# Macaron block: routed experts, chunked recurrent attention with MLP, routed experts

A Trainium2 kernel in Tile, and a series of changes to it. Each change is traced through the code, then its result is given.

`first_norm` normalises the input and forms router logits, and `route` keeps up to `CAP` = 1280 tokens for each of eight experts. For each expert, `experts` builds bf16 one-hot tiles `bb` and `oa` on VectorE and sums 64 matmuls into `pi` to recover token indices and weights. GpSimd then gathers ten blocks of 128 rows, which TensorE transposes and VectorE copies into `xT`. Three column blocks of at most 512 pass through the gate and up matmuls, Silu, a product and the down matmul, and GpSimd scatter-adds the rows into `acc`; `attention` runs between the two expert layers. Recorded tile accesses order the engines, with two slots per tag in `ep`, four in `gp`, and eight PSUM banks shared by `pg`, `pu`, `po`, `pi` and `tpx`.

## The inputs

The reference program's inputs, by name, type and shape:

~~~text
L0_attn_x: float32 [4, 2048, 256]
L0_attn_ln1_w: float32 [256]
L0_attn_qw: float32 [256, 256]
L0_attn_kw: float32 [256, 256]
L0_attn_vw: float32 [256, 256]
L0_attn_bw: float32 [256, 8]
L0_attn_aw: float32 [256, 8]
L0_attn_A_log: float32 [8]
L0_attn_dt_bias: float32 [8]
L0_attn_gw: float32 [256, 256]
L0_attn_onorm_w: float32 [32]
L0_attn_ow: float32 [256, 256]
L0_attn_ln2_w: float32 [256]
L0_attn_fcw: float32 [256, 1024]
L0_attn_pw: float32 [1024, 256]
L0_ffn_router_w: float32 [8, 256]
L0_ffn_wg: float32 [8, 256, 1024]
L0_ffn_wu: float32 [8, 256, 1024]
L0_ffn_wd: float32 [8, 1024, 256]
~~~

## The kernel

This version passes the check below. Parts that the changes do not touch are left out, as marked.

~~~python
from contextlib import ExitStack
import numpy as np
import concourse.bass as bass
import concourse.tile as tile
from concourse import mybir
from concourse._compat import with_exitstack
F32 = mybir.dt.float32
BF16 = mybir.dt.bfloat16
I32 = mybir.dt.int32
AF = mybir.ActivationFunctionType
ALU = mybir.AluOpType
AX = mybir.AxisListType
PSUM = bass.MemoryType.PSUM
DRAM = bass.MemoryType.DRAM
P = 128
B = 4
C = 32
GC = 4
D = 256
H = 8
HD = 32
E = 8
FF = 1024
LN_EPS = 1e-5
RMS_EPS = 1e-6
RSQRT_MAGIC = float(0x5F3759DF)
_COLS = {}
_W = 0
for _n, _w in (
    ("ident", P), ("blk", P), ("after", P), ("upto", P), ("prior", P), ("mle", C), ("eye", C), ("rev8", E),
    ("before", P), ("iota", P), ("below", C),
):
    _COLS[_n] = (_W, _W + _w)
    _W += _w
_KEPT = _COLS["before"][0]
_PLACE = _W
_PLACES = 64
_FIND = _W + 4 * _PLACES
_STEPS = 60
_FINDS = 2 * P + E + _STEPS
def constants():
    p = np.arange(P)
    b, t = p // C, p % C
    same = b[:, None] == b[None, :]
    c = {
        "ident": np.eye(P),
        "blk": same,
        "before": same & (t[:, None] < t[None, :]),
        "after": same & (t[:, None] > t[None, :]),
# ... lines 50 to 57 left out
    out = np.zeros((P, _FIND + _FINDS), np.float32)
    for n, (lo, hi) in _COLS.items():
        out[:, lo:hi] = c[n]
    ch = np.arange(_PLACES)[None, :]
# ... lines 62 to 66 left out
    steps = [k << b for b in range(28, -1, -2) for k in range(4)]
    find = (
        p[:, None] // k == p[None, :] // k, p[:, None] < p[None, :], p[:, None] == k * np.arange(E),
        np.broadcast_to(np.array(steps, np.int32).view(np.float32), (P, _STEPS)),
    )
    out[:, _FIND:] = np.concatenate(find, axis=1)
    return out
def bc(ap, axes, shape):
    for a in axes:
        ap = ap.unsqueeze(a)
    return ap.to_broadcast(list(shape))
@with_exitstack
def macaron_kernel(
    ctx: ExitStack,
    tc: tile.TileContext,
    x, ln1_w, qw, kw, vw, bw, aw, A_log, dt_bias, gw, onorm_w, ow, ln2_w, fcw, pw,
    router_w, wg, wu, wd, consts, out,
):
    nc = tc.nc
    T = x.shape[1]
    NCH = T // C
    NG = NCH // GC
    N = B * T
    CAP = max(1, int(1.25 * N / E))
    NT = -(-CAP // P)
    HC = NCH // 2
    assert NT * P == CAP and NCH == _PLACES
    xf, outf = (a.rearrange("b t d -> (b t) d") for a in (x, out))
    cpool = ctx.enter_context(tc.tile_pool(name="consts", bufs=1))
    dram = ctx.enter_context(tc.tile_pool(name="scratch", bufs=1, space=DRAM))
    cst = cpool.tile([P, _KEPT], F32, name="cst")
    nc.sync.dma_start(out=cst, in_=consts[:, :_KEPT])
    K = {n: cst[:, lo:hi] for n, (lo, hi) in _COLS.items() if hi <= _KEPT}
    ident = K["ident"]
    before16 = cpool.tile([P, P], BF16, name="before16")
    blk16 = cpool.tile([P, P], BF16, name="blk16")
    iota16 = cpool.tile([P, P], BF16, name="iota16")
    ident16 = cpool.tile([P, P], BF16, name="ident16")
    below16 = cpool.tile([P, C], BF16, name="below16")
    with tc.tile_pool(name="cst_b", bufs=1) as bp:
        brief = bp.tile([P, _W - _KEPT], F32, name="cst_b")
        nc.sync.dma_start(out=brief, in_=consts[:, _KEPT:_W])
        for n, dst in (("before", before16), ("iota", iota16), ("below", below16)):
            nc.vector.tensor_copy(dst, brief[:, _COLS[n][0] - _KEPT : _COLS[n][1] - _KEPT])
        nc.vector.tensor_copy(blk16, K["blk"])
        nc.vector.tensor_copy(ident16, K["ident"])
    rw = cpool.tile([P, 2, E], F32, name="rw")
    with tc.tile_pool(name="rwp", bufs=1) as rp, tc.tile_pool(name="rwps", bufs=1, space=PSUM) as rps:
        rw_raw = rp.tile([E, D], F32, name="rw_raw")
        nc.sync.dma_start(out=rw_raw, in_=router_w)
        rwt = rps.tile([P, 2, E], F32, name="rwt")
        for k in range(2):
            nc.tensor.transpose(rwt[:, k, :], rw_raw[:, k * P : (k + 1) * P], ident[:E, :E])
        nc.vector.tensor_copy(rw, rwt)
    def rsqrt(pool, y, a, n, tag):
        half = pool.tile([P, n], F32, tag=f"rsq_h{tag}", name="rsq_h")
        w = pool.tile([P, n], F32, tag=f"rsq_w{tag}", name="rsq_w")
        nc.vector.tensor_scalar(y.bitcast(I32), a.bitcast(I32), -0.5, RSQRT_MAGIC, ALU.mult, ALU.add)
        nc.vector.tensor_scalar(half, a, -0.5, None, ALU.mult)
        for _ in range(3):
            nc.vector.tensor_tensor(w, y, y, ALU.mult)
            nc.vector.tensor_tensor(w, w, half, ALU.mult)
            nc.vector.scalar_tensor_tensor(y, w, 1.5, y, ALU.add, ALU.mult)
    def load_group(xt, g, rows):
        for b in range(B):
            r0 = b * T + g * GC * C
            nc.sync.dma_start(
                out=xt[b * C : (b + 1) * C, :, :],
                in_=rows[r0 : r0 + GC * C, :].rearrange("(c t) d -> t c d", t=C),
            )
    def store_group(rows, xt, g):
        for b in range(B):
            r0 = b * T + g * GC * C
            nc.sync.dma_start(
                out=rows[r0 : r0 + GC * C, :].rearrange("(c t) d -> t c d", t=C),
                in_=xt[b * C : (b + 1) * C, :, :],
            )
    def top2(pool, logits, W):
        n = logits.shape[1]
        TE = [P, n, E]
        def t(shape, name):
            return pool.tile(shape, F32, tag=f"t2_{name}", name=name)
# ... lines 149 to 157 left out
        for k in range(2):
# ... lines 159 to 164 left out
            if k == 0:
                nc.vector.scalar_tensor_tensor(pr, ohk, -2.0, pr, ALU.mult, ALU.add)
            oh.append(ohk)
            mk.append(mxk)
        den = t([P, n], "den")
        nc.vector.tensor_tensor(den, mk[0], mk[1], ALU.add)
# ... lines 171 to 176 left out
    def first_norm(brief, W, xn_d):
        MC = 8
        xc, nc_ = (a.rearrange("(p c) d -> p c d", p=P) for a in (xf, xn_d))
        logits = brief.tile([P, NCH, E], F32, name="logits")
        with tc.tile_pool(name="in", bufs=3) as ip, tc.tile_pool(name="in_t", bufs=3, space=PSUM) as tps, tc.tile_pool(
            name="in_l", bufs=2, space=PSUM
        ) as lps:
            some = [MC // 2] * 2
            c0 = 0
            for IC in some + [MC] * ((NCH - 2 * MC) // MC) + some:
                xt = ip.tile([P, MC, D], F32, name="xt_in")[:, :IC, :]
                nc.sync.dma_start(out=xt, in_=xc[:, c0 : c0 + IC, :])
                st = ip.tile([P, MC, 6], F32, name="in_st")
                mv = ip.tile([P, MC, 2], F32, name="in_mv")[:, :IC, :]
# ... lines 191 to 193 left out
                ve = ip.tile([P, MC], F32, name="in_ve")[:, :IC]
                nc.vector.tensor_scalar(ve, mv[:, :, 1], LN_EPS, None, ALU.add)
                r = ip.tile([P, MC], F32, name="in_r")[:, :IC]
                rsqrt(ip, r, ve, IC, "in")
                nm = ip.tile([P, MC], F32, name="in_nm")[:, :IC]
                nc.vector.scalar_tensor_tensor(nm, mv[:, :, 0], -1.0, r, ALU.mult, ALU.mult)
                xn = ip.tile([P, MC, D], F32, name="in_xn")[:, :IC, :]
# ... lines 201 to 210 left out
                pl = lps.tile([P, MC, E], F32, name="pl_in")[:, :IC, :]
                for c in range(0, IC, 2):
                    tp = tps.tile([P, 2, 2, P], F32, name="tp_in")
# ... lines 214 to 216 left out
                    xnT = ip.tile([P, 2, 2, P], F32, name="in_xnT")
# ... lines 218 to 229 left out
    def load_expert(wp, e):
        wg_e = wp.tile([P, 2, FF], F32, name="wg_e")
        wu_e = wp.tile([P, 2, FF], F32, name="wu_e")
        wd_e = wp.tile([P, FF // P, D], F32, name="wd_e")
        behind(nc.sync.dma_start(out=wg_e, in_=wg[e].rearrange("(k p) f -> p k f", p=P)))
        behind(nc.sync.dma_start(out=wu_e, in_=wu[e].rearrange("(k p) f -> p k f", p=P)))
        behind(nc.sync.dma_start(out=wd_e, in_=wd[e].rearrange("(k p) d -> p k d", p=P)))
        return wg_e, wu_e, wd_e
    def route(brief, m, W, wp, ready):
        aM = brief.tile([P, E, NCH], BF16, name=f"aM_{m}")
        bM = brief.tile([P, E, NCH], BF16, name=f"bM_{m}")
        wM = [brief.tile([P, E, NCH], BF16, name=f"wM{k}_{m}") for k in range(3)]
        assert NCH <= 256
        ET = [P, E, NCH]
        by_row = m == 1
        with tc.tile_pool(name=f"route{m}", bufs=1) as rp, tc.tile_pool(
            name=f"route_b{m}", bufs=2
        ) as rb, tc.tile_pool(name=f"route_ps{m}", bufs=1, space=PSUM) as ps, tc.tile_pool(
            name=f"route_pb{m}", bufs=2, space=PSUM
        ) as psb:
            find = rp.tile([P, _FINDS], F32, name="find")
            nc.sync.dma_start(out=find, in_=consts[:, _FIND:])
            expert16 = rp.tile([P, P], BF16, name="expert16")
            nc.vector.tensor_copy(expert16, find[:, :P])
            ahead16 = rp.tile([P, P], BF16, name="ahead16")
# ... lines 255 to 257 left out
            ones16 = rp.tile([P, P], BF16, name="ones16")
            nc.vector.memset(ones16, 1.0)
            on = rp.tile([P, 2, E, NCH], F32, name="on")
# ... lines 261 to 263 left out
            for k in range(3):
                nc.scalar.copy(wM[k], rest)
                if k < 2:
                    less = rp.tile(ET, F32, name=f"less{k}")
# ... lines 268 to 270 left out
            WL = rp.tile([P, N // 16], F32, name="WL")
# ... lines 272 to 276 left out
            tl = rp.tile([P, 1], I32, name="tl")
            nc.vector.memset(tl, 0)
            for n in range(_STEPS // 4):
                cand = rb.tile([P, 4], I32, tag="cand", name="cand")
# ... lines 281 to 283 left out
                cnt = rb.tile([P, 3], F32, tag="cnt", name="cnt")
                for k in range(3):
                    over = rb.tile([P, N // 16], BF16, tag="over", name="over")
# ... lines 287 to 290 left out
                cnt16 = rb.tile([P, 3], BF16, tag="cnt16", name="cnt16")
                nc.vector.tensor_scalar(cnt16, cnt, -256.0, None, ALU.add)
                pc = psb.tile([P, 3], F32, tag="pc", name="pc")
# ... lines 294 to 298 left out
                tl = rb.tile([P, 1], I32, tag="tl", name="tl")
                nc.vector.tensor_reduce(tl.bitcast(F32), cand.bitcast(F32), AX.X, ALU.max)
            PE3 = [P, 3, E]
            t3 = rp.tile(PE3, BF16, name="t3")
            tf = [rp.tile([P, E], F32, name=f"tf{k}") for k in range(2)]
# ... lines 304 to 308 left out
            p3 = psb.tile(PE3, F32, tag="pc", name="p3")
            nc.tensor.matmul(
                p3.rearrange("p k e -> p (k e)"), ones16, t3.rearrange("p k e -> p (k e)"), start=True, stop=True
            )
            thr = rp.tile([P, E], F32, name="thr")
            nc.vector.tensor_reduce(thr, p3.rearrange("p k e -> p e k"), AX.X, ALU.add)
            above = rp.tile(ET, F32, name="above")
            equal = rp.tile(ET, BF16, name="equal")
            upto = rp.tile([P, 2, E, NCH], F32, name="upto")
            eq_c = rp.tile(ET, F32, name="eq_c")
# ... lines 319 to 321 left out
            if by_row:
                nc.scalar.copy(eq_c, equal)
            else:
                pt = psb.tile(ET, F32, tag="pc", name="pt")
                nc.tensor.matmul(pt.rearrange(flat), blk16, equal.rearrange(flat), start=True, stop=True)
                nc.scalar.copy(eq_c, pt)
            nc.vector.tensor_tensor(above, W, thr_b, ALU.is_gt)
            if not by_row:
                pe = psb.tile(ET, F32, tag="pc", name="pe")
                nc.tensor.matmul(pe.rearrange(flat), before16, equal.rearrange(flat), start=True, stop=True)
            for k, x_ in enumerate((above, eq_c)):
                nc.vector.tensor_tensor_scan(
# ... lines 334 to 336 left out
            last16 = rp.tile([P, E], BF16, name="last16")
            nc.vector.tensor_copy(last16, upto[:, 0, :, NCH - 1])
            last_e = rp.tile([P, E], BF16, name="last_e")
            last = rp.tile([P, E], F32, name="last")
            po = ps.tile(PE3, F32, name="po")
            nc.tensor.matmul(po[:, 0, :], ahead16, last16, start=True, stop=True)
            nc.tensor.matmul(po[:, 1, :], ones16, last16, start=True, stop=True)
            if by_row:
                nc.vector.tensor_copy(last_e, upto[:, 1, :, NCH - 1])
                nc.tensor.matmul(po[:, 2, :], ahead16, last_e, start=True, stop=True)
            else:
                nc.vector.tensor_copy(last, upto[:, 1, :, NCH - 1])
                nc.tensor.matmul(po[:, 2, :], K["prior"], last, start=True, stop=True)
            nc.vector.tensor_tensor(eq_c, upto[:, 1], eq_c, ALU.subtract)
            if not by_row:
                nc.vector.tensor_tensor(eq_c, eq_c, pe, ALU.add)
            off = rp.tile(PE3, F32, name="off")
            nc.vector.tensor_copy(off, po)
            more = rp.tile([P, E], F32, name="more")
            nc.vector.scalar_tensor_tensor(more, off[:, 1], -float(CAP), off[:, 2], ALU.add, ALU.add)
            nc.vector.tensor_tensor(eq_c, eq_c, bc(more, [2], ET), ALU.add)
            kept = rp.tile(ET, F32, name="kept")
            nc.vector.scalar_tensor_tensor(kept, eq_c, 0.0, equal, ALU.is_lt, ALU.mult)
            nc.vector.scalar_tensor_tensor(kept, eq_c, float(CAP + 1), kept, ALU.add, ALU.mult)
            pm = rp.tile(ET, F32, name="pm")
# ... lines 362 to 364 left out
            pmi = rp.tile(ET, I32, name="pmi")
            nc.vector.tensor_scalar(pmi, pm, -1.0, None, ALU.add)
            ai = rp.tile(ET, I32, name="ai")
            nc.vector.tensor_scalar(ai, pmi, P - 1, None, ALU.bitwise_and)
            nc.vector.tensor_copy(aM, ai)
            bi = rp.tile(ET, I32, name="bi")
# ... lines 371 to 373 left out
    def places(rp, m):
        lo = _PLACE + 2 * (m - 1) * NCH
        place = rp.tile([P, 2 * NCH], F32, name="place")
        nc.sync.dma_start(out=place, in_=consts[:, lo : lo + 2 * NCH])
        place16 = rp.tile([P, 2, NCH], BF16, name="place16")
        nc.vector.tensor_copy(place16.rearrange("p a c -> p (a c)"), place)
        return place16
    def experts(m, wp, ready, place16, aM, bM, wM, xn_d, acc):
        with tc.tile_pool(name=f"ex{m}", bufs=2) as ep, tc.tile_pool(name=f"ex_g{m}", bufs=4) as gp, tc.tile_pool(
            name=f"ex_ps{m}", bufs=2, space=PSUM
        ) as ps, tc.tile_pool(name=f"ex_p1{m}", bufs=1, space=PSUM) as ps1:
            for e in range(E):
                wg_e, wu_e, wd_e = ready[e] if e < len(ready) else load_expert(wp, e)
                bb = ep.tile([P, NCH, 5, NT], BF16, name="bb")
                SH = [P, NCH, NT]
                one = ep.tile(SH, BF16, name="one")
                nc.vector.tensor_tensor(
                    one, bc(bM[:, e, :], [2], SH), bc(iota16[:, :NT], [1], SH), ALU.is_equal
                )
                for k, of in enumerate((place16[:, 0], place16[:, 1], *(w[:, e, :] for w in wM))):
                    nc.vector.tensor_tensor(bb[:, :, k, :], one, bc(of, [2], SH), ALU.mult)
                pi = ps1.tile([P, 5, NT], F32, name="pi")
                for hf in range(NCH // HC):
                    oa = ep.tile([P, HC, P], BF16, name="oa")
                    nc.vector.tensor_tensor(
                        oa, bc(aM[:, e, hf * HC : (hf + 1) * HC], [2], [P, HC, P]),
                        bc(iota16, [1], [P, HC, P]), ALU.is_equal,
                    )
                    for c in range(HC):
                        cc = hf * HC + c
                        nc.tensor.matmul(pi, oa[:, c, :], bb[:, cc, :, :], start=(cc == 0), stop=(cc == NCH - 1))
                pis = ep.tile([P, 5, NT], F32, name="pis")
                nc.vector.tensor_copy(pis, pi)
                idx = ep.tile([P, NT], I32, name="idx")
                nc.vector.scalar_tensor_tensor(idx, pis[:, 0, :], float(P), pis[:, 1, :], ALU.mult, ALU.add)
                ws = ep.tile([P, NT], F32, name="ws")
                nc.vector.tensor_tensor(ws, pis[:, 3, :], pis[:, 4, :], ALU.add)
                nc.vector.tensor_tensor(ws, ws, pis[:, 2, :], ALU.add)
                xT = ep.tile([P, 2, CAP], F32, name="xT")
                for t in range(NT):
                    xg = gp.tile([P, D], F32, name="xg")
                    nc.gpsimd.indirect_dma_start(
                        out=xg, out_offset=None, in_=xn_d[:],
                        in_offset=bass.IndirectOffsetOnAxis(ap=idx[:, t : t + 1], axis=0),
                    )
                    tp = ps1.tile([P, 2, P], F32, name="tpx")
                    for k in range(2):
                        nc.tensor.transpose(tp[:, k, :], xg[:, k * P : (k + 1) * P], ident)
                    nc.vector.tensor_copy(xT[:, :, t * P : (t + 1) * P], tp)
                for t0 in range(0, NT, 4):
                    nt = min(4, NT - t0)
                    n = nt * P
                    cols = slice(t0 * P, t0 * P + n)
                    hT = ep.tile([P, FF // P, 4 * P], F32, name="hT")
                    for f in range(FF // P):
                        fs = slice(f * P, (f + 1) * P)
                        pg = ps.tile([P, 4 * P], F32, name="pg")
                        pu = ps.tile([P, 4 * P], F32, name="pu")
                        for k in range(2):
                            nc.tensor.matmul(pg[:, :n], wg_e[:, k, fs], xT[:, k, cols], start=(k == 0), stop=(k == 1))
                        for k in range(2):
                            nc.tensor.matmul(pu[:, :n], wu_e[:, k, fs], xT[:, k, cols], start=(k == 0), stop=(k == 1))
                        sg = ep.tile([P, 4 * P], F32, name="sg")
                        nc.scalar.activation(sg[:, :n], pg[:, :n], AF.Silu)
                        nc.vector.tensor_tensor(hT[:, f, :n], sg[:, :n], pu[:, :n], ALU.mult)
                    for t in range(t0, t0 + nt):
                        po = ps.tile([P, D], F32, name="po")
                        for f in range(FF // P):
                            nc.tensor.matmul(
                                po, hT[:, f, (t - t0) * P : (t - t0 + 1) * P], wd_e[:, f, :],
                                start=(f == 0), stop=(f == FF // P - 1),
                            )
                        eo = gp.tile([P, D], F32, name="eo")
                        nc.scalar.activation(eo, po, AF.Identity, scale=ws[:, t : t + 1])
                        nc.gpsimd.indirect_dma_start(
                            out=acc[:], out_offset=bass.IndirectOffsetOnAxis(ap=idx[:, t : t + 1], axis=0),
                            in_=eo, in_offset=None, compute_op=ALU.add,
                        )
    def attention(x1_d, logits, xn_d, x2_d):
        GH = GC * H
        CH = [P, GC, H]
        CHI = [P, GC, H, C]
        HF = C // 2
        with ExitStack() as st:
            def pool(name, bufs, **kw):
                return st.enter_context(tc.tile_pool(name=f"at_{name}", bufs=bufs, **kw))
            wp, p1, p2, p3, p4 = pool("w", 1), pool("1", 1), pool("2", 2), pool("3", 3), pool("4", 4)
            p5, p6 = pool("5", 5), pool("6", 6)
            pv = pool("v", 12)
            pj = pool("pj", 2, space=PSUM)
            tpp = pool("tp", 2, space=PSUM)
            mp = pool("m", 2, space=PSUM)
            chp = pool("ch", 2, space=PSUM)
            wk = wp.tile([P, 2, 4 * D], F32, name="wk")
# ... lines 468 to 471 left out
            wba = wp.tile([P, 2, 2 * H], F32, name="wba")
            for j, w in enumerate((bw, aw)):
                nc.sync.dma_start(out=wba[:, :, j * H : (j + 1) * H], in_=w.rearrange("(k p) f -> p k f", p=P))
            wo = wp.tile([P, 2, D], F32, name="wo")
            nc.sync.dma_start(out=wo, in_=ow.rearrange("(k p) f -> p k f", p=P))
            wf = wp.tile([P, 2, FF], F32, name="wf")
            nc.sync.dma_start(out=wf, in_=fcw.rearrange("(k p) f -> p k f", p=P))
            wpj = wp.tile([P, FF // P, D], F32, name="wpj")
            nc.sync.dma_start(out=wpj, in_=pw.rearrange("(k p) d -> p k d", p=P))
            n1 = wp.tile([P, 2], F32, name="n1")
            n2 = wp.tile([P, 2], F32, name="n2")
# ... lines 483 to 485 left out
            on = wp.tile([P, 1], F32, name="on")
# ... lines 487 to 493 left out
            nA = wp.tile([P, H], F32, name="nA")
# ... lines 495 to 497 left out
            dtb = wp.tile([P, H], F32, name="dtb")
            nc.sync.dma_start(out=dtb, in_=dt_bias.partition_broadcast(P))
            def by_sequence(out, lhsT, rhs, first):
                for b in range(B):
                    q = slice(b * C, (b + 1) * C)
                    nc.tensor.matmul(
                        out[q], lhsT[q], rhs[q], start=first, stop=True, skip_group_check=True
                    )
            def newton(p, y, a, n, tag):
                w = p.tile([P, n], F32, tag=f"nw_{tag}", name="nw")
                nc.vector.tensor_scalar(y.bitcast(I32), a.bitcast(I32), -0.5, RSQRT_MAGIC, ALU.mult, ALU.add)
                for half, add in ((-3 / 16, 9 / 16), (64 / 9, -10 / 3)):
                    nc.vector.scalar_tensor_tensor(w, y, half, y, ALU.mult, ALU.mult)
                    nc.vector.tensor_tensor(w, w, a, ALU.mult)
                    nc.vector.scalar_tensor_tensor(w if add < 0 else y, w, add, w if add < 0 else y, ALU.add, ALU.mult)
                nc.vector.scalar_tensor_tensor(y, w, 5.0, y, ALU.add, ALU.mult)
            def stats(xt, c, mv):
                sx = p4.tile([P, 6], F32, tag="ln_st", name="ln_st")
                nc.vector.bn_stats(sx, xt[:, c, :])
                nc.vector.bn_aggr(mv[:, c, :], sx)
            def transposed(src, dst):
                tp = tpp.tile([P, 2, P], F32, tag="tp", name="tp")
                for k in range(2):
                    nc.tensor.transpose(tp[:, k, :], src[:, k * P : (k + 1) * P], ident)
                with urgent():
                    nc.scalar.copy(dst, tp)
            def urgent():
                return tc.high_priority(offset=2000)
            def first():
                return tc.high_priority(offset=1000)
            live = {}
            def stage_load(g):
                G = live[g] = {}
                xt = G["xt"] = p5.tile([P, GC, D], F32, tag="xt", name="xt")
                load_group(xt, g, x1_d)
                mv = G["mv"] = p6.tile([P, GC, 2], F32, tag="mv", name="mv")
                yield 0, 6
# ... lines 535 to 537 left out
                vv = p5.tile([P, 2, GC], F32, tag="vv", name="vv")
                r = G["r"] = p6.tile([P, 2, GC], F32, tag="r", name="r")
# ... lines 540 to 542 left out
                nm = G["nm"] = p6.tile([P, GC], F32, tag="nm", name="nm")
                nc.vector.scalar_tensor_tensor(nm, mv[:, :, 0], -1.0, r[:, 0, :], ALU.mult, ALU.mult)
                yield 0, 0.4, False, 1.8
            def stage_proj(g):
                G = live[g]
                xt, mv, r = G["xt"], G["mv"], G["r"]
                kq = G["kq"] = p2.tile([P, GC, 2, H, HD], F32, tag="kq", name="kq")
                ba = G["ba"] = p2.tile([P, GC, 2, H], F32, tag="ba", name="ba")
                vg = G["vg"] = []
                yield 0, 0.2
                for c in range(GC):
                    hh = p3.tile([P, D], F32, tag="hh", name="hh")
# ... lines 555 to 558 left out
                    hT = p3.tile([P, 2, P], F32, tag="hT", name="hT")
                    transposed(hh, hT)
                    yield 0.25, 0.7
                    vg.append(pv.tile([P, 2, H, HD], F32, tag="vg", name="vg"))
                    for j, dst in ((0, kq[:, c]), (1, vg[c])):
                        pp = pj.tile([P, 2 * D], F32, tag="pj", name="pp")
# ... lines 565 to 573 left out
                    pb = tpp.tile([P, 2 * H], F32, tag="tp", name="pb")
# ... lines 575 to 578 left out
            def stage_prep(g):
                G = live[g]
                kq, ba = G["kq"], G["ba"]
                be = p2.tile(CH, F32, tag="be", name="be")
                nc.scalar.activation(be, ba[:, :, 0, :], AF.Exp, scale=-1.0)
                za = p1.tile(CH, F32, tag="za", name="za")
                ea = p1.tile(CH, F32, tag="ea", name="ea")
# ... lines 586 to 593 left out
                with first():
                    sa = p1.tile(CH, F32, tag="sa", name="sa")
# ... lines 596 to 599 left out
                with first():
                    s2 = p1.tile(CH, F32, tag="s2", name="s2")
                    nc.vector.tensor_tensor(s2, sa, sa, ALU.mult)
                    qa = p1.tile(CH, F32, tag="qa", name="qa")
# ... lines 604 to 609 left out
                with first():
# ... lines 611 to 613 left out
                    gg = p1.tile(CH, F32, tag="gg", name="gg")
                    nc.vector.tensor_tensor(gg, za, bc(nA, [1], CH), ALU.mult)
                yield 0, 0.2, False, 1.4, True
                gm = p1.tile(CHI, F32, tag="gm", name="gm")
                for c in range(GC):
                    nc.gpsimd.tensor_tensor(gm[:, c], bc(gg[:, c], [2], [P, H, C]), bc(K["mle"], [1], [P, H, C]), ALU.mult)
                ss = p1.tile([P, GC, 2, H], F32, tag="ss", name="ss")
                for c in range(GC):
                    sq = p3.tile([P, 2, H, C], F32, tag="kqT", name="sq")
# ... lines 623 to 628 left out
                pe = tpp.tile([P, 2, GH], F32, tag="tp", name="pe")
# ... lines 630 to 632 left out
                eG = p2.tile([P, 2, GC, H], F32, tag="eG", name="eG")
                nc.scalar.activation(eG.rearrange("p a c h -> p a (c h)"), pe, AF.Exp)
                ed = p1.tile([P, GH, C], F32, tag="ed", name="ed")
                for i in range(2):
                    hs = slice(i * GH // 2, (i + 1) * GH // 2)
                    pd = mp.tile([P, GH // 2, C], F32, tag="m", name="pd")
# ... lines 639 to 647 left out
                rk = G["rk"] = p4.tile([P, GC, 2, H], F32, tag="rk", name="rk")
# ... lines 649 to 656 left out
                KP = G["KP"] = p2.tile([P, GC, H, 2, C], F32, tag="KP", name="KP")
                WQD = G["WQD"] = p2.tile([P, GC, H, 3, C], F32, tag="WQD", name="WQD")
                A = p1.tile([P, GC, H, C], F32, tag="A", name="A")
# ... lines 660 to 662 left out
                for c in range(GC + 1):
                    if c < GC:
                        kqT.append(p3.tile([P, 2, H, C], F32, tag="kqT", name="kqT"))
# ... lines 666 to 674 left out
                    pg = mp.tile([P, H, 2, C], F32, tag="m", name="pgk")
# ... lines 676 to 684 left out
                X = p1.tile([P, C * C], F32, tag="gm", name="X")
# ... lines 686 to 703 left out
                for j in range(1, C - 1):
                    n = C - 1 - j
                    tm = p1.tile([P, C * C // 4], F32, tag="tm", name="tm")
# ... lines 707 to 719 left out
                XT = G["XT"] = p2.tile([P, GC, H, C], F32, tag="XT", name="XT")
# ... lines 721 to 725 left out
                for c in range(GC):
                    pW = mp.tile([P, H, C], F32, tag="m", name="pW")
# ... lines 728 to 732 left out
            def stage_chain(g):
                G = live[g]
                vg, XT, WQD, KP = (G[n] for n in ("vg", "XT", "WQD", "KP"))
                HH = H // 2
                xt, r, nm = (G[n] for n in ("xt", "r", "nm"))
                O = p1.tile([P, GC, H, HD], F32, tag="O", name="O")
                os_ = p1.tile([P, GC, H], F32, tag="os", name="os_")
                for c in range(GC):
                    pc = [chp.tile([P, HH, 3, C], F32, tag="ch", name="pc") for _ in range(2)]
# ... lines 742 to 747 left out
                    for f in range(2):
                        for i in range(HH):
                            by_sequence(pc[f][:, i], live["S", f][:, i, :], WQD[:, c, f * HH + i], False)
                        Z.append(p2.tile([P, HH, C], F32, tag=f"Z{f}", name="Z"))
# ... lines 752 to 754 left out
                    for f in range(2):
                        for i in range(HH):
                            by_sequence(pc[f][:, i, 1:], Z[f][:, i, :], KP[:, c, f * HH + i], False)
                        OS = p2.tile([P, HH, 2, C], F32, tag=f"S{f}", name="OS")
# ... lines 759 to 763 left out
                    so = p2.tile([P, H, HD], F32, tag="so", name="so")
# ... lines 765 to 771 left out
                ro = p2.tile(CH, F32, tag="ro", name="ro")
# ... lines 773 to 778 left out
                x1 = G["x1"] = p2.tile([P, GC, D], F32, tag="x1", name="x1")
                sx = G["sx"] = p2.tile([P, GC], F32, tag="sx", name="sx")
                for c in range(GC):
# ... lines 782 to 784 left out
                    oT = p3.tile([P, 2, P], F32, tag="hT", name="oT")
# ... lines 786 to 790 left out
                    pp = tpp.tile([P, D], F32, tag="tp", name="ppo")
# ... lines 792 to 795 left out
                    junk = p2.tile([P, D], F32, tag="so", name="junk")
                    nc.scalar.activation(junk, x1[:, c, :], AF.Square, accum_out=sx[:, c : c + 1])
                    yield 0.86, 0.2, False, 0.42, True
            def stage_out(g):
                G = live[g]
                xt, x1, sx = (G[n] for n in ("xt", "x1", "sx"))
                nc.vector.tensor_scalar(sx, sx, 1.0 / D, RMS_EPS, ALU.mult, ALU.add)
                rx = p2.tile([P, GC], F32, tag="rx", name="rx")
# ... lines 804 to 807 left out
                mv = p2.tile([P, GC, 2], F32, tag="mv2", name="mv2")
                for c0 in range(0, GC, 2):
                    hT2 = p2.tile([P, 2, 2 * P], F32, tag="hT2", name="hT2")
                    for i in range(2):
                        c = c0 + i
                        hh = p3.tile([P, D], F32, tag="hh", name="hh2")
# ... lines 814 to 817 left out
                    mT = p1.tile([P, FF // P, 2 * P], F32, tag="mT", name="mT")
                    for f in range(0, FF // P, 2):
                        pm_ = pj.tile([P, 2, 2 * P], F32, tag="pj", name="pm_")
# ... lines 821 to 830 left out
                    for i in range(2):
                        c = c0 + i
                        py = pj.tile([P, D], F32, tag="pj", name="py")
# ... lines 834 to 845 left out
                ve = p2.tile([P, GC], F32, tag="ve", name="ve")
                nc.vector.tensor_scalar(ve, mv[:, :, 1], LN_EPS, None, ALU.add)
                r3 = p2.tile([P, GC], F32, tag="r3", name="r3")
                newton(p2, r3, ve, GC, "r")
                nm3 = p2.tile([P, GC], F32, tag="nm3", name="nm3")
                nc.vector.scalar_tensor_tensor(nm3, mv[:, :, 0], -1.0, r3, ALU.mult, ALU.mult)
                yield 0, 0.5, False, 1.6
                xn = p1.tile([P, GC, D], F32, tag="xn", name="xn")
                for c in range(GC):
# ... lines 855 to 858 left out
                    xnT = p3.tile([P, 2, P], F32, tag="hT", name="xnT")
                    transposed(xn[:, c, :], xnT)
                    yield 0.25, 0.7
                    pl = tpp.tile([P, E], F32, tag="tp", name="pl")
# ... lines 863 to 865 left out
                    yield 0.4, 0.3
                store_group(xn_d, xn, g)
                del live[g]
            plans = {}
            def weave(stages, period):
                now = since = 0.0
                small = False
                last = len(stages) - 1
                taken = set()
                def vector(t, work, urgent):
                    n, k = round(10 * work), round(10 * t)
                    while n > 0:
# ... lines 878 to 889 left out
                while done[last] < NG - 1:
                    for i, (begin, n, stage, held) in enumerate(stages):
                        g = done[i] + 1
                        if todo[i] or g == NG or (i and done[i - 1] < g):
                            continue
                        if all(done[j] >= g - b for j, b in held):
                            known = plans.get(stage)
                            todo[i] = [now, 0.0, n, stage(g), known, plans.setdefault(stage, []), 0]
                    ready = [i for i, t in enumerate(todo) if t and t[0] <= now]
                    if not ready:
                        now = min(t[0] for t in todo if t)
                        continue
                    turn = small if now - since < (1.6 if small else 2.4) else not small
                    def rank(i):
                        t = todo[i]
                        coming = t[4][t[6]] if t[4] and t[6] < len(t[4]) else (0, 0, False)
                        due = (done[i] + 1 + stages[i][0]) * period + t[1]
                        return bool(coming[0]) and 1 + (coming[2] != turn), due
                    i = min(ready, key=rank)
                    t = todo[i]
                    step = next(t[3], None)
                    if step is None:
                        todo[i] = None
                        done[i] += 1
                        continue
                    pe, wait, is_small, work, urgent = (*step, *(False, 0, False)[len(step) - 2 :])
                    step = (pe, wait + work, is_small)
                    if t[4] is None:
                        t[5].append(step)
                    t[6] += 1
                    if step[0] and is_small != small:
                        small, since = not small, now
                        now += 0.2
                    now += step[0]
                    begin = now if step[0] else t[0]
                    end = vector(begin, work, urgent)
                    t[0] = (begin if urgent is None else end) + wait
                    total = sum(x[0] + x[1] for x in t[4]) if t[4] else t[2]
                    t[1] += (step[0] + step[1]) / total * t[2]
            for f in range(2):
                live["S", f] = p2.tile([P, H // 2, 2, C], F32, tag=f"S{f}", name="S0")[:, :, 1]
# ... lines 931 to 937 left out
            )
            with tc.manual_schedule(engines={mybir.EngineType.PE}):
                weave(stages, 78)
    keep = ctx.enter_context(tc.tile_pool(name="keep", bufs=1))
    xn1 = dram.tile([N, D], F32, name="xn1")
    xn2 = dram.tile([N, D], F32, name="xn2")
    x1_d = dram.tile([N, D], F32, name="x1_d")
    wl_d = dram.tile([E, P, NCH], F32, name="wl_d")
    with tc.tile_pool(name="brief1", bufs=1) as brief:
        W = brief.tile([P, E, NCH], F32, name="W1")
        first_norm(brief, W, xn1)
        with tc.tile_pool(name="ex_w1", bufs=2) as wp, tc.tile_pool(name="place1", bufs=1) as rp:
            ready, place16 = [], places(rp, 1)
            found = route(brief, 1, W, wp, ready)
            experts(1, wp, ready, place16, *found, xn1, x1_d)
    logits2 = keep.tile([P, NCH, E], F32, name="logits2")
    attention(x1_d, logits2, xn2, outf)
    with tc.tile_pool(name="brief2", bufs=1) as brief:
        W = brief.tile([P, E, NCH], F32, name="W2")
        with tc.tile_pool(name="top2", bufs=1) as pool:
            top2(pool, logits2, W)
        with tc.tile_pool(name="ex_w2", bufs=2) as wp, tc.tile_pool(name="place2", bufs=1) as rp:
            ready, place16 = [], places(rp, 2)
            found = route(brief, 2, W, wp, ready)
            experts(2, wp, ready, place16, *found, xn2, outf)
_INS = [
# ... lines 964 to 967 left out
def kernel(**inputs):
# ... lines 969 to 973 left out
    for name, a in given:
        a = np.ascontiguousarray(a)
        arrays[f"in_{name}_dram"] = a
        args.append(
            nc.dram_tensor(f"in_{name}_dram", a.shape, mybir.dt.from_np(a.dtype), kind="ExternalInput").ap()
        )
    shape = tuple(inputs["L0_attn_x"].shape)
    out = nc.dram_tensor("out_0_dram", shape, F32, kind="ExternalOutput").ap()
# ... lines 982 to 986 left out
~~~

## The check

Each version is built for the chip and then run in the instruction-level simulator with its race detector on. The run must end, and the outputs must be finite and agree with the reference within bounds. A version can fail by a data race (a PSUM bank conflict among them), a semaphore race, a deadlock, NaN or inf, wrong values, a read of memory that it has not written, or a refusal by the build. The simulator fills memory that was never written with NaN and refuses most reads of bytes that still belong to an earlier tile. Tile gives a tile its slot at its first write; tiles of one tag take their slots in the order in which the code first writes them, while other ready work may be reordered; a deadlock over slots is found when the kernel is built.

## Change 1, to the kernel above

~~~diff
--- before.py
+++ after.py
@@ -89,7 +89,7 @@
     N = B * T
     CAP = max(1, int(1.25 * N / E))
     NT = -(-CAP // P)
-    HC = NCH // 2
+    HC = NCH // 4
     assert NT * P == CAP and NCH == _PLACES
     xf, outf = (a.rearrange("b t d -> (b t) d") for a in (x, out))
     cpool = ctx.enter_context(tc.tile_pool(name="consts", bufs=1))
@@ -382,8 +382,8 @@
         with tc.tile_pool(name=f"ex{m}", bufs=2) as ep, tc.tile_pool(name=f"ex_g{m}", bufs=4) as gp, tc.tile_pool(
             name=f"ex_ps{m}", bufs=2, space=PSUM
         ) as ps, tc.tile_pool(name=f"ex_p1{m}", bufs=1, space=PSUM) as ps1:
-            for e in range(E):
-                wg_e, wu_e, wd_e = ready[e] if e < len(ready) else load_expert(wp, e)
+            slots = {}
+            def one_hot(e):
                 bb = ep.tile([P, NCH, 5, NT], BF16, name="bb")
                 SH = [P, NCH, NT]
                 one = ep.tile(SH, BF16, name="one")
@@ -392,16 +392,22 @@
                 )
                 for k, of in enumerate((place16[:, 0], place16[:, 1], *(w[:, e, :] for w in wM))):
                     nc.vector.tensor_tensor(bb[:, :, k, :], one, bc(of, [2], SH), ALU.mult)
-                pi = ps1.tile([P, 5, NT], F32, name="pi")
+                parts = []
                 for hf in range(NCH // HC):
-                    oa = ep.tile([P, HC, P], BF16, name="oa")
+                    oa = ep.tile([P, HC, P], BF16, name="oa", bufs=4)
                     nc.vector.tensor_tensor(
                         oa, bc(aM[:, e, hf * HC : (hf + 1) * HC], [2], [P, HC, P]),
                         bc(iota16, [1], [P, HC, P]), ALU.is_equal,
                     )
-                    for c in range(HC):
-                        cc = hf * HC + c
-                        nc.tensor.matmul(pi, oa[:, c, :], bb[:, cc, :, :], start=(cc == 0), stop=(cc == NCH - 1))
+                    parts.append(oa)
+                slots[e] = bb, parts
+            def find(e):
+                bb, parts = slots[e]
+                pi = ps1.tile([P, 5, NT], F32, name="pi")
+                for c in range(NCH):
+                    nc.tensor.matmul(
+                        pi, parts[c // HC][:, c % HC, :], bb[:, c, :, :], start=(c == 0), stop=(c == NCH - 1)
+                    )
                 pis = ep.tile([P, 5, NT], F32, name="pis")
                 nc.vector.tensor_copy(pis, pi)
                 idx = ep.tile([P, NT], I32, name="idx")
@@ -410,16 +416,29 @@
                 nc.vector.tensor_tensor(ws, pis[:, 3, :], pis[:, 4, :], ALU.add)
                 nc.vector.tensor_tensor(ws, ws, pis[:, 2, :], ALU.add)
                 xT = ep.tile([P, 2, CAP], F32, name="xT")
-                for t in range(NT):
-                    xg = gp.tile([P, D], F32, name="xg")
-                    nc.gpsimd.indirect_dma_start(
-                        out=xg, out_offset=None, in_=xn_d[:],
-                        in_offset=bass.IndirectOffsetOnAxis(ap=idx[:, t : t + 1], axis=0),
-                    )
-                    tp = ps1.tile([P, 2, P], F32, name="tpx")
-                    for k in range(2):
-                        nc.tensor.transpose(tp[:, k, :], xg[:, k * P : (k + 1) * P], ident)
-                    nc.vector.tensor_copy(xT[:, :, t * P : (t + 1) * P], tp)
+                slots[e] = idx, ws, xT
+            def gather(e, t):
+                idx, ws, xT = slots[e]
+                xg = gp.tile([P, D], F32, name="xg")
+                nc.gpsimd.indirect_dma_start(
+                    out=xg, out_offset=None, in_=xn_d[:],
+                    in_offset=bass.IndirectOffsetOnAxis(ap=idx[:, t : t + 1], axis=0),
+                )
+                tp = ps1.tile([P, 2, P], F32, name="tpx")
+                for k in range(2):
+                    nc.tensor.transpose(tp[:, k, :], xg[:, k * P : (k + 1) * P], ident)
+                nc.scalar.copy(xT[:, :, t * P : (t + 1) * P], tp)
+            one_hot(0)
+            find(0)
+            for t in range(4):
+                gather(0, t)
+            for e in range(E):
+                wg_e, wu_e, wd_e = ready[e] if e < len(ready) else load_expert(wp, e)
+                idx, ws, xT = slots[e]
+                more = {(0, i): (0, 4 + i) for i in range(NT - 4)} if e == 0 else {}
+                if e + 1 < E:
+                    more |= {(1, 2 + i): (e + 1, i) for i in range(6)}
+                    more |= {(2, 2 * i): (e + 1, 6 + i) for i in range(NT - 6)}
                 for t0 in range(0, NT, 4):
                     nt = min(4, NT - t0)
                     n = nt * P
@@ -436,6 +455,10 @@
                         sg = ep.tile([P, 4 * P], F32, name="sg")
                         nc.scalar.activation(sg[:, :n], pg[:, :n], AF.Silu)
                         nc.vector.tensor_tensor(hT[:, f, :n], sg[:, :n], pu[:, :n], ALU.mult)
+                        if (t0 // 4, f) in more:
+                            gather(*more[t0 // 4, f])
+                    if t0 == 0 and e + 1 < E:
+                        one_hot(e + 1)
                     for t in range(t0, t0 + nt):
                         po = ps.tile([P, D], F32, name="po")
                         for f in range(FF // P):
@@ -449,6 +472,8 @@
                             out=acc[:], out_offset=bass.IndirectOffsetOnAxis(ap=idx[:, t : t + 1], axis=0),
                             in_=eo, in_offset=None, compute_op=ALU.add,
                         )
+                    if t0 == 0 and e + 1 < E:
+                        find(e + 1)
     def attention(x1_d, logits, xn_d, x2_d):
         GH = GC * H
         CH = [P, GC, H]
@@ -949,7 +974,8 @@
         with tc.tile_pool(name="ex_w1", bufs=2) as wp, tc.tile_pool(name="place1", bufs=1) as rp:
             ready, place16 = [], places(rp, 1)
             found = route(brief, 1, W, wp, ready)
-            experts(1, wp, ready, place16, *found, xn1, x1_d)
+            with tc.manual_schedule(engines={mybir.EngineType.PE}):
+                experts(1, wp, ready, place16, *found, xn1, x1_d)
     logits2 = keep.tile([P, NCH, E], F32, name="logits2")
     attention(x1_d, logits2, xn2, outf)
     with tc.tile_pool(name="brief2", bufs=1) as brief:
@@ -959,7 +985,8 @@
         with tc.tile_pool(name="ex_w2", bufs=2) as wp, tc.tile_pool(name="place2", bufs=1) as rp:
             ready, place16 = [], places(rp, 2)
             found = route(brief, 2, W, wp, ready)
-            experts(2, wp, ready, place16, *found, xn2, outf)
+            with tc.manual_schedule(engines={mybir.EngineType.PE}):
+                experts(2, wp, ready, place16, *found, xn2, outf)
 _INS = [
     "L0_attn_x", "L0_attn_ln1_w", "L0_attn_qw", "L0_attn_kw", "L0_attn_vw", "L0_attn_bw", "L0_attn_aw",
     "L0_attn_A_log", "L0_attn_dt_bias", "L0_attn_gw", "L0_attn_onorm_w", "L0_attn_ow", "L0_attn_ln2_w",
~~~

The change splits `experts` into `one_hot`, `find` and `gather`, spreads the next expert's gathers over the current expert's blocks, and wraps both calls in `tc.manual_schedule` for PE. Two things are to be checked: whether every column block of `xT` is gathered before the matmuls that read it, and whether the PE's written order can proceed with the slots of `tpx`, `xg`, `oa` and `xT`.

`CAP` is 1280, `NT` is 10 and `FF // P` is 8, so `f` runs 0 to 7 and `t0 // 4` runs 0 to 2. Expert 0 gets gathers 0 to 3 ahead of the loop and 4 to 9 at keys (0, 0) to (0, 5), ahead of its `t0` 4 block. Expert e + 1 gets 0 to 5 at (1, 2) to (1, 7) and 6 to 9 at (2, 0), (2, 2), (2, 4), (2, 6), after `find(e + 1)` has set `slots[e + 1]`. Every column block of `xT` is thus written above the matmuls that read it.

`tpx`, with one slot, is filled and copied out within one `gather`; `xg`, with four, is last read by the same transposes. The four `oa` tiles of expert e are last read in `find(e)`, above `one_hot(e + 1)`. `xT` has two slots: that of e is last read at `t0` 8 of e, and `gather(e + 2, 0)` stands in block 1 of expert e + 1. Every slot the PE's written order waits for is freed by lines above, so no wait closes a circle.

Verdict: it passes the check.

Result: the version passed the check.

## Change 2, on top of change 1

~~~diff
--- before.py
+++ after.py
@@ -974,8 +974,7 @@
         with tc.tile_pool(name="ex_w1", bufs=2) as wp, tc.tile_pool(name="place1", bufs=1) as rp:
             ready, place16 = [], places(rp, 1)
             found = route(brief, 1, W, wp, ready)
-            with tc.manual_schedule(engines={mybir.EngineType.PE}):
-                experts(1, wp, ready, place16, *found, xn1, x1_d)
+            experts(1, wp, ready, place16, *found, xn1, x1_d)
     logits2 = keep.tile([P, NCH, E], F32, name="logits2")
     attention(x1_d, logits2, xn2, outf)
     with tc.tile_pool(name="brief2", bufs=1) as brief:
~~~

The change removes `tc.manual_schedule` from the first `experts` call, so the scheduler orders its PE instructions, and keeps it on the second. Two things are to be checked: whether the first call's `gather` and `find` work for the next expert can obtain `tpx`, `pi` and `xT` slots in any order chosen, and whether every `xT` block is written before the `pg` and `pu` matmuls read it.

In the first call `pi` and `tpx` have one slot each and `xT` two. One `find` runs its 64 matmuls into `pi` and empties it with `nc.vector.tensor_copy(pis, pi)`. One `gather` fills `tpx` with two transposes and empties it with `nc.scalar.copy`. `xT` of expert e has its last reader at `t0` 8 of e, while `gather(e + 2, 0)`, the first write two tiles on, comes in block 1 of e + 1.

The free scheduler may move ready PE work, yet first writes of a tag keep code order. The earliest unscheduled instruction therefore finds its inputs produced and its slot's previous tile finished, and work stays possible. The second call's `ex2` pools have the same tags and counts, and its PE follows code order, in which every release stands above the write that needs it.

`FF // P` is 8. Expert 0 gathers 0 to 3 before the loop and 4 to 9 at `f` 0 to 5 of block 0. Expert e + 1 gathers 0 to 5 at `f` 2 to 7 of block 1 and 6 to 9 at `f` 0, 2, 4, 6 of block 2. All ten copies stand above its `pg` and `pu` matmuls, which wait for them as recorded reads.

Verdict: it passes the check.

Result: the version passed the check.

## Change 3, on top of change 1

~~~diff
--- before.py
+++ after.py
@@ -435,10 +435,10 @@
             for e in range(E):
                 wg_e, wu_e, wd_e = ready[e] if e < len(ready) else load_expert(wp, e)
                 idx, ws, xT = slots[e]
-                more = {(0, i): (0, 4 + i) for i in range(NT - 4)} if e == 0 else {}
+                more = {(0, 2 * i): (0, 4 + i) for i in range(NT - 4)} if e == 0 else {}
                 if e + 1 < E:
-                    more |= {(1, 2 + i): (e + 1, i) for i in range(6)}
-                    more |= {(2, 2 * i): (e + 1, 6 + i) for i in range(NT - 6)}
+                    more |= {(1, 4 + 2 * i): (e + 1, i) for i in range(6)}
+                    more |= {(2, 4 * i): (e + 1, 6 + i) for i in range(NT - 6)}
                 for t0 in range(0, NT, 4):
                     nt = min(4, NT - t0)
                     n = nt * P
@@ -985,7 +985,7 @@
         with tc.tile_pool(name="ex_w2", bufs=2) as wp, tc.tile_pool(name="place2", bufs=1) as rp:
             ready, place16 = [], places(rp, 2)
             found = route(brief, 2, W, wp, ready)
-            with tc.manual_schedule(engines={mybir.EngineType.PE}):
+            if True:
                 experts(2, wp, ready, place16, *found, xn2, outf)
 _INS = [
     "L0_attn_x", "L0_attn_ln1_w", "L0_attn_qw", "L0_attn_kw", "L0_attn_vw", "L0_attn_bw", "L0_attn_aw",
~~~

The change spaces the keys of `more` more widely over `f` and replaces the second call's `tc.manual_schedule` with `if True:`. Two things are to be checked: whether the loops over `t0` and `f` visit every key of `more`, so that each `xT` is filled before its matmuls, and whether the second `experts` call keeps a legal PE order and slot assignment under the scheduler.

`FF // P` is 8, so `f` runs 0 to 7, and `NT` is 10. For expert 0 the keys `(0, 2 * i)` with i 0 to 5 carry `f` 0, 2, 4, 6, 8 and 10. The test `(t0 // 4, f) in more` meets only the first four, which call gathers 4 to 7. Gathers 0 to 3 stand before the loop, so blocks 8 and 9 of expert 0's `xT` have no writer.

In the first call the PE keeps the written order. Blocks `t0` 0 and 4 read columns 0 to 1024, which are filled. At `t0` 8 `cols` is 1024 to 1280, and the `pg` matmul at `f` 0 reads `xT[:, k, cols]`. No copy produces those columns, so no wait covers them, and unwritten bytes are read.

The second call, now under `if True:`, still fills and empties `pi` within one `find` and `tpx` within one `gather`, so its slots raise no circle. It builds the same short `more` and carries the same fault, but it stands after `attention`; the first call reaches the unwritten columns before it.

Verdict: it reads memory that it has not written, or goes out of bounds.

Result: the version read memory that it had not written, or went out of bounds.

~~~text
RuntimeError: Attempt to read data for sbuf tensor xT_1536 (id: 340) accessed memory that's uninitialized
~~~
